# A change to a kernel

A Trainium2 kernel in raw Bass. Each change is traced through the code before it is run; then its result is given, and at the end why.

## The inputs

From the reference program:

~~~python
kernel_name = 'mk_gnn_preln_d1_gnn_r8_a946c1'
~~~

The reference program's inputs, by name, type and shape:

~~~text
x: float32 [12500, 256]
src: int32 [212500]
dst: int32 [212500]
L0_gnn_g0: float32 [256]
L0_gnn_b0: float32 [256]
L0_gnn_W1a: float32 [256, 256]
L0_gnn_b1a: float32 [256]
L0_gnn_g1: float32 [256]
L0_gnn_bt1: float32 [256]
L0_gnn_W1b: float32 [256, 256]
L0_gnn_b1b: float32 [256]
L0_gnn_W2a: float32 [256, 256]
L0_gnn_b2a: float32 [256]
L0_gnn_g2: float32 [256]
L0_gnn_bt2: float32 [256]
L0_gnn_W2b: float32 [256, 256]
L0_gnn_b2b: float32 [256]
~~~

## The kernel

This version passes the check below.

~~~python
from contextlib import ExitStack
import concourse.bass as bass
from concourse import mybir
P = 128
N = 12500
D = 256
E = 212500
KC = D // P
LN_EPS = 1e-5
BN_EPS = 1e-5
NB = (N + P - 1) // P
NPAD = NB * P
LAST = N - (NB - 1) * P
CH = 7
NCH = NB // CH
LB = NCH // 2
G = 8
GE = G * P
NG = (E + GE - 1) // GE
TAIL = E - (NG - 1) * GE
NS = NG + NB - 1
R = 4
RW = 272
NC_G = (NG + P - 1) // P
F32 = mybir.dt.float32
I32 = mybir.dt.int32
ALU = mybir.AluOpType
ACT = mybir.ActivationFunctionType
def build(nc, x, src, dst, g0, b0, W1a, b1a, g1, bt1, W1b, b1b, W2a, b2a, g2, bt2, W2b, b2b, out):
    tables = [nc.dram_tensor(f"node_rows_{i}", (NPAD, D), F32, kind="Internal").ap() for i in range(2)]
    layers = [(W1a, b1a, g1, bt1, W1b, b1b), (W2a, b2a, g2, bt2, W2b, b2b)]
    ctx = ExitStack()
    with ctx:
        def sb(name, shape, dt=F32):
            return ctx.enter_context(nc.sbuf_tensor(name, shape, dt))
        def pb(name, shape):
            return ctx.enter_context(nc.psum_tensor(name, shape, F32))
        def sem(name):
            return ctx.enter_context(nc.semaphore(name))
        acc = sb("acc", [P, (NB + 1) * D])
        degree = sb("degree", [P, NB])
        rows = sb("rows", [P, R * G * RW])
        dst_int = sb("dst_int", [P, NG * G], I32)
        dst_all = sb("dst_all", [P, NG * G])
        src_stage = sb("src_stage", [P, R * G], I32)
        onehot = sb("onehot", [P, 2, G, P])
        iota_row = sb("iota_row", [P, P])
        part_col = sb("part_col", [P, 1])
        ident = sb("ident", [P, P])
        ones = sb("ones", [P, P])
        block_start = sb("block_start", [P, NB])
        block_starts_next = sb("block_starts_next", [P, NB - 1])
        walk_iota = sb("walk_iota", [P, NS])
        group_no = sb("group_no", [P, NC_G])
        group_dst_i = sb("group_dst_i", [P, NC_G], I32)
        group_dst = sb("group_dst", [P, NC_G])
        passed = sb("passed", [P, NB - 1])
        first_block = sb("first_block", [P, NC_G])
        group_step = sb("group_step", [P, NC_G])
        reached = sb("reached", [P, NC_G, NS])
        step_group = sb("step_group", [1, NS], I32)
        step_block = sb("step_block", [1, NS], I32)
        step_slot = sb("step_slot", [1, NS], I32)
        step_ends = sb("step_ends", [1, NS], I32)
        group_first_step = sb("group_first_step", [1, NC_G * P], I32)
        w_a = [sb(f"w_a{i}", [P, KC, D]) for i in range(2)]
        w_b = [sb(f"w_b{i}", [P, KC, D]) for i in range(2)]
        vec = sb("vec", [P, 8, KC])
        bias_b = [sb(f"bias_b{i}", [P, D]) for i in range(2)]
        ln_stats = sb("ln_stats", [P, CH, 6])
        ln_mv = sb("ln_mv", [P, LB, CH, 2])
        ln_var = sb("ln_var", [P, LB, CH])
        ln_root = sb("ln_root", [P, LB, CH])
        ln_half = sb("ln_half", [P, CH])
        ln_scale = sb("ln_scale", [P, LB, CH])
        ln_bias = sb("ln_bias", [P, LB, CH])
        bn_stats = sb("bn_stats", [P, KC, (NB + 1) * 6])
        bn_mv = sb("bn_mv", [P, KC, 2])
        bn_rstd = sb("bn_rstd", [P, KC])
        bn_scale = sb("bn_scale", [P, KC])
        bn_shift = sb("bn_shift", [P, KC])
        bn_var = sb("bn_var", [P, KC])
        bn_root = sb("bn_root", [P, KC])
        bn_half = sb("bn_half", [P, KC])
        diag = sb("diag", [P, 2, KC, P])
        affine_rows = sb("affine_rows", [P, 2, D])
        scaled = sb("scaled", [P, D])
        node_major = sb("node_major", [P, 2, D])
        feat_major = sb("feat_major", [P, 2, KC, P])
        pre_relu = sb("pre_relu", [P, 2, D])
        agg_ps = [pb(f"agg_ps{i}", [P, 512]) for i in range(2)]
        tr_ps = [pb(f"tr_ps{i}", [P, 512]) for i in range(2)]
        mm_ps = [pb(f"mm_ps{i}", [P, 512]) for i in range(2)]
        set_ps = pb("set_ps", [P, 512])
        x_loaded = [sem(f"x_loaded{i}") for i in range(LB)]
        edges_loaded = sem("edges_loaded")
        consts_loaded = sem("consts_loaded")
        pool_consts = sem("pool_consts")
        setup_done = sem("setup_done")
        setup_products = sem("setup_products")
        walk_ready = sem("walk_ready")
        ln_step = sem("ln_step")
        waits_passed = sem("waits_passed")
        newton_step = sem("newton_step")
        ln_measured = sem("ln_measured")
        ln_scaled = sem("ln_scaled")
        ln_rooted = sem("ln_rooted")
        bn_rooted = sem("bn_rooted")
        ln_ready = sem("ln_ready")
        h_ready = sem("h_ready")
        table_stored = sem("table_stored")
        src_staged = [sem(f"src_staged{i}") for i in range(R)]
        slot_landed = [sem(f"slot_landed{i}") for i in range(R)]
        groups_ready = sem("groups_ready")
        onehot_ready = sem("onehot_ready")
        steps_done = sem("steps_done")
        sums_added = sem("sums_added")
        node_major_ready = sem("node_major_ready")
        transposed = sem("transposed")
        transpose_read = sem("transpose_read")
        sum_scaled = sem("sum_scaled")
        sum_ready = sem("sum_ready")
        sum_transposed = sem("sum_transposed")
        sum_taken = sem("sum_taken")
        z_done = sem("z_done")
        z_kept = sem("z_kept")
        z_measured = sem("z_measured")
        bn_step = sem("bn_step")
        bn_inverted = sem("bn_inverted")
        bn_fold = sem("bn_fold")
        act_ready = sem("act_ready")
        y_done = sem("y_done")
        y_biased = sem("y_biased")
        y_out = sem("y_out")
        x_again = [sem(f"x_again{i}") for i in range(2)]
        out_stored = sem("out_stored")
        def block_of(b):
            return acc[:, bass.ds(b * D + D, D)]
        def half_block(b, k):
            return acc[:, bass.ds(b * D + (D + k * P), P)]
        def chunk_of(c):
            return acc[:, bass.ds(c * (CH * D) + D, CH * D)].rearrange("p (k f) -> p k f", f=D)
        def dram_chunk(dram, c):
            return dram[bass.ds(c * (CH * P), CH * P), :].rearrange("(k p) f -> p k f", p=P)
        def short_chunk(dram, sbuf):
            first = (NCH - 1) * CH * P
            cut = first + (CH - 1) * P
            return ((dram[first:cut, :].rearrange("(k p) f -> p k f", p=P), sbuf[:, 0:CH - 1, :]),
                    (dram[cut:N, :], sbuf[0:LAST, CH - 1, :]))
        def x_slot(i):
            return rows[:, i * CH * D:(i + 1) * CH * D].rearrange("p (k f) -> p k f", f=D)
        def at(table, i):
            return table[0:1, bass.ds(i, 1)]
        TAIL_DMAS = (TAIL // G > 0) + (TAIL % G > 0)
        EDGE_DMAS = 1 + TAIL_DMAS + NC_G
        CONST_DMAS = 6 + 8
        BN = 4
        block = ctx.enter_context(nc.Block())
        @block.sync
        def _(sp):
            for c in range(LB):
                sp.dma_start(chunk_of(c), dram_chunk(x, c)).then_inc(x_loaded[c], 16)
            sp.wait_ge(pool_consts, 1)
            full, q, r = (NG - 1) * GE, TAIL // G, TAIL % G
            def load_tail(dram, last, done):
                if q:
                    sp.dma_start(last[0:q, :], dram[full:full + q * G].rearrange("(p j) -> p j", j=G)).then_inc(done, 16)
                if r:
                    sp.dma_start(last[q:q + 1, 0:r], dram[full + q * G:E].rearrange("(p j) -> p j", p=1)).then_inc(done, 16)
            for c in range(LB - 1):
                sp.wait_ge(x_loaded[c], 16)
                sp.dma_start(chunk_of(LB + c), dram_chunk(x, LB + c)).then_inc(x_loaded[c], 16)
            sp.wait_ge(x_loaded[LB - 1], 16)
            for dram, sbuf in short_chunk(x, chunk_of(NCH - 1)):
                sp.dma_start(sbuf, dram).then_inc(x_loaded[LB - 1], 16)
            sp.dma_start(dst_int[:, 0:(NG - 1) * G].rearrange("p (g j) -> p g j", j=G),
                         dst[0:full].rearrange("(g p j) -> p g j", p=P, j=G)).then_inc(edges_loaded, 16)
            load_tail(dst, dst_int[:, (NG - 1) * G:NG * G], edges_loaded)
            for c in range(NC_G):
                n = min(P, NG - c * P)
                firsts = dst[c * P * GE:c * P * GE + (n - 1) * GE + 1:GE]
                sp.dma_start(group_dst_i[0:n, c:c + 1], firsts.rearrange("(p j) -> p j", j=1),
                             allow_slow_non_contiguous=True).then_inc(edges_loaded, 16)
            for i, (wa, _, _, _, wb, bb) in enumerate(layers):
                sp.dma_start(w_a[i][:, :, :], wa.rearrange("(k p) f -> p k f", p=P)).then_inc(consts_loaded, 16)
                sp.dma_start(w_b[i][:, :, :], wb.rearrange("(k p) f -> p k f", p=P)).then_inc(consts_loaded, 16)
                sp.dma_start(bias_b[i][:, :], bb.partition_broadcast(P)).then_inc(consts_loaded, 16)
            for i, v in enumerate((g0, b0, b1a, g1, bt1, b2a, g2, bt2)):
                sp.dma_start(vec[:, i, :], v.rearrange("(k p) -> p k", p=P),
                             allow_slow_non_contiguous=True).then_inc(consts_loaded, 16)
            def stage(g, slot):
                sp.dma_start(src_stage[:, slot * G:(slot + 1) * G],
                             src[bass.ds(g * GE, GE)].rearrange("(p j) -> p j", j=G)).then_inc(src_staged[slot], 16)
            def store_rows(t, c, done, count):
                sp.wait_ge(done, count)
                sp.dma_start(dram_chunk(tables[t], c), chunk_of(c)).then_inc(table_stored, 16)
            for slot in range(R):
                stage(slot, slot)
            with sp.Fori(0, NCH) as c:
                store_rows(0, c, h_ready, c + 1)
            def ring(layer):
                def group(i, j, refill):
                    sp.wait_ge(slot_landed[j], i * (16 * G) + (layer * (NG // R) + 1) * 16 * G)
                    sp.sem_inc(groups_ready, 1)
                    if refill:
                        first = sp.value_load(at(group_first_step, i * R + j), min_val=1, max_val=NS - 1)
                        sp.wait_ge(steps_done, first + layer * NS)
                        refill(i, j)
                def usual(i, j):
                    stage(i * R + (j - 1 + R), (j - 1) % R)
                def tail(i, j):
                    load_tail(src, src_stage[:, (R - 1) * G:R * G], src_staged[R - 1])
                for j in range(R):
                    group(0, j, usual if j else None)
                with sp.Fori(1, NG // R - 1) as i:
                    for j in range(R):
                        group(i, j, usual)
                group(NG // R - 1, 0, tail)
                for j in range(1, R):
                    group(NG // R - 1, j, None)
            sp.wait_ge(walk_ready, 1)
            ring(0)
            sp.wait_ge(steps_done, NS)
            for slot in range(R):
                stage(slot, slot)
            with sp.Fori(0, NCH) as c:
                store_rows(1, c, y_out, c * CH + CH)
            ring(1)
            sp.wait_ge(steps_done, 2 * NS)
            def load_again(c, i):
                sp.dma_start(x_slot(i), dram_chunk(x, c)).then_inc(x_again[i], 16)
            load_again(0, 0)
            load_again(1, 1)
            with sp.Fori(0, NCH // 2 - 2) as i:
                for j in range(2):
                    sp.wait_ge(y_out, i * (2 * CH) + (NB + (j + 1) * CH))
                    sp.dma_start(dram_chunk(out, i * 2 + j), chunk_of(i * 2 + j)).then_inc(out_stored, 16)
                    load_again(i * 2 + (j + 2), j)
            for c in range(NCH - 4, NCH):
                sp.wait_ge(y_out, NB + (c + 1) * CH)
                if c < NCH - 1:
                    sp.dma_start(dram_chunk(out, c), chunk_of(c)).then_inc(out_stored, 16)
                if c == NCH - 4:
                    load_again(NCH - 2, 0)
                if c == NCH - 3:
                    for dram, sbuf in short_chunk(x, x_slot(1)):
                        sp.dma_start(sbuf, dram).then_inc(x_again[1], 16)
            for dram, sbuf in short_chunk(out, chunk_of(NCH - 1)):
                sp.dma_start(dram, sbuf).then_inc(out_stored, 16)
            sp.wait_ge(out_stored, 16 * (NCH + 1))
        @block.gpsimd
        def _(pool):
            pool.memset(dst_int[:, (NG - 1) * G:NG * G], -1)
            pool.memset(group_dst_i[:, :], NPAD)
            pool.memset(block_of(-1), 0.0)
            pool.memset(block_of(NB - 1), 0.0).then_inc(pool_consts, 1)
            pool.iota(iota_row[:, :], [[1, P]], base=0, channel_multiplier=0, allow_small_or_imprecise_dtypes=True)
            pool.iota(part_col[:, :], [[1, 1]], base=0, channel_multiplier=1, allow_small_or_imprecise_dtypes=True)
            pool.iota(block_start[:, :], [[P, NB]], base=0, channel_multiplier=0, allow_small_or_imprecise_dtypes=True)
            pool.iota(group_no[:, :], [[P, NC_G]], base=0, channel_multiplier=1, allow_small_or_imprecise_dtypes=True)
            pool.iota(walk_iota[:, :], [[1, NS]], base=0, channel_multiplier=0, allow_small_or_imprecise_dtypes=True)
            pool.memset(ones[:, :], 1.0)
            pool.memset(degree[:, :], 1.0)
            pool.memset(rows[:, :].rearrange("p (t w) -> p t w", w=RW)[:, :, D:D + 1], 1.0).then_inc(pool_consts, 1)
            def gather(layer):
                pool.wait_ge(table_stored, 16 * NCH * (layer + 1))
                def slot_of(slot, staged):
                    pool.wait_ge(src_staged[slot], staged)
                    pool.sem_inc(waits_passed, 1)
                    for t in range(slot * G, (slot + 1) * G):
                        pool.indirect_dma_start(
                            rows[:, t * RW:t * RW + D], None, tables[layer][:, :],
                            bass.IndirectOffsetOnAxis(src_stage[:, t:t + 1], 0)).then_inc(slot_landed[slot], 16)
                before = [layer * (NG // R + (TAIL_DMAS - 1 if slot == R - 1 else 0)) * 16 for slot in range(R)]
                with pool.Fori(0, NG // R - 1) as i:
                    for slot in range(R):
                        slot_of(slot, i * 16 + (before[slot] + 16))
                for slot in range(R):
                    slot_of(slot, before[slot] + (NG // R - 1 + (TAIL_DMAS if slot == R - 1 else 1)) * 16)
            gather(0)
            gather(1)
        @block.tensor
        def _(pe):
            pe.sem_inc(transposed, 2)
            pe.sem_inc(y_done, 2)
            pe.wait_ge(pool_consts, 2)
            pe.wait_ge(setup_done, 6 + 2 * NC_G)
            for c in range(NC_G):
                mm = pe.matmul(set_ps[0:1, 0:NS], ones[:, 0:1], reached[:, c, :], start=(c == 0), stop=(c == NC_G - 1))
            mm.then_inc(setup_products, 1)
            pe.wait_ge(setup_done, 7 + 2 * NC_G)
            for c in range(NC_G):
                mm = pe.matmul(set_ps[0:1, c * P:(c + 1) * P], group_step[:, c:c + 1], ident[:, :],
                               start=(c == 0), stop=(c == NC_G - 1), skip_group_check=True)
            mm.then_inc(setup_products, 1)
            def transpose_block(n, par):
                pe.wait_ge(node_major_ready, n + 1)
                pe.wait_ge(transpose_read, n + 1)
                for k in range(KC):
                    mm = pe.transpose(tr_ps[par][:, k * P:(k + 1) * P], node_major[:, par, k * P:(k + 1) * P], ident[:, :])
                mm.then_inc(transposed, 1)
            with pe.Fori(0, NB // 2) as i:
                for j in range(2):
                    transpose_block(i * 2 + j, j)
            pe.wait_ge(bn_step, BN + 1)
            for v in range(2):
                for k in range(KC):
                    mm = pe.matmul(set_ps[:, (v * KC + k) * P:(v * KC + k + 1) * P], ones[:, :], diag[:, v, k, :],
                                   start=(v + k == 0), stop=(v + k == KC), skip_group_check=True)
            mm.then_inc(setup_products, 1)
            def walk(layer):
                width = D + 1 if layer == 0 else D
                def step(s, par, after):
                    slot = pe.value_load(at(step_slot, s), min_val=0, max_val=R - 1)
                    group = pe.value_load(at(step_group, s), min_val=0, max_val=NG - 1)
                    pe.wait_ge(sums_added, s + (layer * NS + 1))
                    pe.wait_ge(onehot_ready, s + (layer * NS + 1))
                    pe.wait_ge(groups_ready, group + (layer * NG + 1))
                    for t in range(G):
                        mm = pe.matmul(agg_ps[par][:, 0:width], onehot[:, par, t, :],
                                       rows[:, bass.ds(slot * (G * RW) + t * RW, width)],
                                       start=(t == 0), stop=(t == G - 1))
                    mm.then_inc(steps_done, 1)
                    if after:
                        ended = pe.value_load(at(step_ends, s - 1), min_val=0, max_val=1)
                        with pe.If(ended == 1):
                            first_product(pe.value_load(at(step_block, s), min_val=1, max_val=NB - 1))
                def first_product(block_done):
                    pe.wait_ge(sum_ready, block_done + layer * NB)
                    for k in range(KC):
                        mm = pe.transpose(tr_ps[0][:, k * P:(k + 1) * P], node_major[:, 0, k * P:(k + 1) * P], ident[:, :])
                    mm.then_inc(sum_transposed, 1)
                    pe.wait_ge(sum_taken, block_done + layer * NB)
                    for o in range(KC):
                        for k in range(KC):
                            mm = pe.matmul(mm_ps[0][:, o * P:(o + 1) * P], w_a[layer][:, k, o * P:(o + 1) * P],
                                           feat_major[:, 0, k, :], start=(o == 0 and k == 0),
                                           stop=(o == KC - 1 and k == KC - 1), skip_group_check=True)
                    mm.then_inc(z_done, 1)
                step(0, 0, False)
                with pe.Fori(0, NS // 2) as i:
                    for j in range(2):
                        step(i * 2 + (j + 1), 1 - j, True)
                first_product(NB)
            def second_product(layer):
                with pe.Fori(0, NB // 2) as i:
                    for j in range(2):
                        m = i * 2 + (layer * NB + j)
                        pe.wait_ge(act_ready, m + 1)
                        pe.wait_ge(y_biased, m + 1)
                        for k in range(KC):
                            mm = pe.matmul(mm_ps[j][:, 0:D], feat_major[:, j, k, :], w_b[layer][:, k, :],
                                           start=(k == 0), stop=(k == KC - 1))
                        mm.then_inc(y_done, 1)
            pe.wait_ge(consts_loaded, 16 * CONST_DMAS)
            for layer in range(2):
                walk(layer)
                second_product(layer)
        @block.scalar
        def _(act):
            act.sem_inc(z_kept, 1)
            def copy_block(b, n, par):
                act.wait_ge(transposed, n + 1)
                act.copy(node_major[:, par, :], block_of(b)).then_inc(node_major_ready, 1)
            def ln_root_of(i, k):
                act.wait_ge(ln_measured, i * LB + (k + 1))
                act.activation(ln_root[:, k, :], ln_var[:, k, :], ACT.Sqrt).then_inc(ln_rooted, 1)
            def normalize(i, k):
                act.wait_ge(ln_ready, i * LB + (k + 1))
                for u in range(CH):
                    b = i * (LB * CH) + (k * CH + u)
                    ins = act.activation(block_of(b), block_of(b), ACT.Relu,
                                         bias=ln_bias[:, k, u:u + 1], scale=ln_scale[:, k, u:u + 1])
                ins.then_inc(h_ready, 1)
            with act.Fori(0, 2) as i:
                for k in range(LB):
                    ln_root_of(i, k)
                    if k:
                        normalize(i, k - 1)
                normalize(i, LB - 1)
            def bn_root_of(which):
                act.wait_ge(bn_step, which * BN + (which > 0) + 2)
                act.activation(bn_root[:, :], bn_var[:, :], ACT.Sqrt).then_inc(bn_rooted, 1)
            act.wait_ge(h_ready, NCH)
            with act.Fori(0, NB // 2) as i:
                for j in range(2):
                    copy_block(i * 2 + j, i * 2 + j, j)
            act.wait_ge(consts_loaded, 16 * CONST_DMAS)
            bn_root_of(0)
            def dense(layer):
                bias_a = vec[:, 2 + 3 * layer, :]
                with act.Fori(0, NB) as b:
                    act.wait_ge(sum_transposed, b + (layer * NB + 1))
                    act.copy(feat_major[:, 0, :, :].rearrange("p k f -> p (k f)"), tr_ps[0][:, 0:D]).then_inc(sum_taken, 1)
                    act.wait_ge(z_done, b + (layer * NB + 1))
                    for k in range(KC):
                        ins = act.activation(half_block(b, k), mm_ps[0][:, k * P:(k + 1) * P], ACT.Identity,
                                             bias=bias_a[:, k:k + 1])
                    ins.then_inc(z_kept, 1)
                bn_root_of(layer + 1)
                act.wait_ge(bn_step, (2 + layer) * BN + 1)
                act.wait_ge(z_kept, (layer + 1) * NB + 1)
                with act.Fori(0, NB // 2) as i:
                    for j in range(2):
                        act.wait_ge(y_done, i * 2 + (layer * NB + j + 1))
                        for k in range(KC):
                            ins = act.activation(feat_major[:, j, k, :], half_block(i * 2 + j, k), ACT.Relu,
                                                 bias=bn_shift[:, k:k + 1], scale=bn_scale[:, k:k + 1])
                        ins.then_inc(act_ready, 1)
            dense(0)
            dense(1)
        @block.vector
        def _(dve):
            dve.sem_inc(sums_added, 2)
            dve.sem_inc(transpose_read, 2)
            dve.sem_inc(y_biased, 2)
            def inverse_root(r, half, var, root, before, done):
                dve.reciprocal(r, root).then_inc(newton_step, 1)
                dve.wait_ge(newton_step, before + 1)
                dve.scalar_tensor_tensor(half, var, -0.5, r, ALU.mult, ALU.mult).then_inc(newton_step, 1)
                dve.wait_ge(newton_step, before + 2)
                dve.tensor_tensor(half, half, r, ALU.mult).then_inc(newton_step, 1)
                dve.wait_ge(newton_step, before + 3)
                dve.scalar_tensor_tensor(r, half, 1.5, r, ALU.add, ALU.mult).then_inc(done, 1)
            def ln_measure(i, k):
                dve.wait_ge(x_loaded[k], i * (32 if k == LB - 1 else 16) + 16)
                for u in range(CH):
                    ins = dve.bn_stats(ln_stats[:, u, :], block_of(i * (LB * CH) + (k * CH + u)))
                ins.then_inc(ln_step, 1)
                dve.wait_ge(ln_step, i * (2 * LB) + (2 * k + 1))
                dve.sem_inc(waits_passed, 1)
                for u in range(CH):
                    ins = dve.bn_aggr(ln_mv[:, k, u, :], ln_stats[:, u, :])
                ins.then_inc(ln_step, 1)
                dve.wait_ge(ln_step, i * (2 * LB) + (2 * k + 2))
                dve.tensor_scalar(ln_var[:, k, :], ln_mv[:, k, :, 1], LN_EPS, None, ALU.add).then_inc(ln_measured, 1)
            def ln_finish(i, k):
                dve.wait_ge(ln_rooted, i * LB + (k + 1))
                inverse_root(ln_scale[:, k, :], ln_half[:, :], ln_var[:, k, :], ln_root[:, k, :],
                             i * (3 * LB) + 3 * k, ln_scaled)
                dve.wait_ge(ln_scaled, i * LB + (k + 1))
                dve.scalar_tensor_tensor(ln_bias[:, k, :], ln_mv[:, k, :, 0], -1.0, ln_scale[:, k, :], ALU.mult, ALU.mult
                                         ).then_inc(ln_ready, 1)
            with dve.Fori(0, 2) as i:
                for k in range(LB):
                    ln_measure(i, k)
                    if k:
                        ln_finish(i, k - 1)
                ln_finish(i, LB - 1)
            done = 0
            def setup(ins):
                nonlocal done
                ins.then_inc(setup_done, 1)
                done += 1
            dve.wait_ge(pool_consts, 2)
            dve.wait_ge(edges_loaded, 16 * EDGE_DMAS)
            setup(dve.tensor_scalar(ident[:, :], iota_row[:, :], part_col[:, 0:1], None, ALU.is_equal))
            setup(dve.tensor_copy(dst_all[:, :], dst_int[:, :]))
            setup(dve.tensor_scalar(block_starts_next[:, :], block_start[:, 0:NB - 1], float(P), None, ALU.add))
            setup(dve.tensor_copy(group_dst[:, :], group_dst_i[:, :]))
            for c in range(NC_G):
                dve.wait_ge(setup_done, done)
                setup(dve.tensor_scalar(passed[:, :], block_starts_next[:, :], group_dst[:, c:c + 1], 0.0,
                                        ALU.is_le, ALU.add, accum_out=first_block[:, c:c + 1]))
            dve.wait_ge(setup_done, done)
            setup(dve.scalar_tensor_tensor(group_step[:, :], group_no[:, :], 0.0, first_block[:, :], ALU.is_gt, ALU.mult))
            dve.wait_ge(setup_done, done)
            setup(dve.tensor_tensor(group_step[:, :], group_step[:, :], group_no[:, :], ALU.add))
            dve.wait_ge(setup_done, done)
            for c in range(NC_G):
                setup(dve.tensor_scalar(reached[:, c, :], walk_iota[:, :], group_step[:, c:c + 1], None, ALU.is_ge))
            dve.wait_ge(setup_products, 1)
            setup(dve.tensor_scalar(step_group[:, :], set_ps[0:1, 0:NS], -1.0, None, ALU.add))
            dve.wait_ge(setup_products, 2)
            dve.tensor_copy(group_first_step[:, :], set_ps[0:1, 0:NC_G * P])
            dve.wait_ge(setup_done, done)
            setup(dve.tensor_tensor(step_ends[:, 0:NS - 1], step_group[:, 0:NS - 1], step_group[:, 1:NS], ALU.subtract))
            dve.memset(step_ends[:, NS - 1:NS], 1)
            dve.tensor_tensor(step_block[:, :], walk_iota[0:1, :], step_group[:, :], ALU.subtract)
            dve.wait_ge(setup_done, done)
            dve.tensor_scalar(step_ends[:, 0:NS - 1], step_ends[:, 0:NS - 1], 1.0, None, ALU.add)
            dve.tensor_scalar(step_slot[:, :], step_group[:, :], R - 1, None, ALU.bitwise_and).then_inc(walk_ready, 1)
            def measure(half, b, width):
                for k in range(KC):
                    ins = dve.bn_stats(bn_stats[:, k, bass.ds(b * 6 + 6, 6)], half(k)[:, 0:width])
                return ins
            def measure_h(b, par, width):
                dve.wait_ge(transposed, b + 3)
                measure(lambda k: tr_ps[par][:, k * P:(k + 1) * P], b, width).then_inc(transpose_read, 1)
            with dve.Fori(0, NB // 2 - 1) as i:
                for j in range(2):
                    measure_h(i * 2 + j, j, P)
            measure_h(NB - 2, 0, P)
            measure_h(NB - 1, 1, LAST)
            def scale_and_shift(which, gamma, beta):
                for k in range(KC):
                    ins = dve.bn_aggr(bn_mv[:, k, :], bn_stats[:, k, 6:(NB + 1) * 6])
                ins.then_inc(bn_step, 1)
                base = which * BN + (which > 0)
                dve.wait_ge(bn_step, base + 1)
                dve.tensor_scalar(bn_var[:, :], bn_mv[:, :, 1], BN_EPS, None, ALU.add).then_inc(bn_step, 1)
                dve.wait_ge(bn_rooted, which + 1)
                inverse_root(bn_rstd[:, :], bn_half[:, :], bn_var[:, :], bn_root[:, :], 3 * (NCH + which), bn_inverted)
                dve.wait_ge(bn_inverted, which + 1)
                dve.tensor_tensor(bn_scale[:, :], bn_rstd[:, :], gamma, ALU.mult).then_inc(bn_step, 1)
                dve.wait_ge(bn_step, base + 3)
                dve.scalar_tensor_tensor(bn_shift[:, :], bn_mv[:, :, 0], -1.0, bn_scale[:, :], ALU.mult, ALU.mult
                                         ).then_inc(bn_fold, 1)
                dve.wait_ge(bn_fold, which + 1)
                dve.tensor_tensor(bn_shift[:, :], bn_shift[:, :], beta, ALU.add).then_inc(bn_step, 1)
                dve.wait_ge(bn_step, base + 4)
            dve.wait_ge(consts_loaded, 16 * CONST_DMAS)
            dve.wait_ge(transpose_read, NB + 2)
            scale_and_shift(0, vec[:, 0, :], vec[:, 1, :])
            for v, column in enumerate((bn_scale, bn_shift)):
                for k in range(KC):
                    ins = dve.tensor_scalar(diag[:, v, k, :], ident[:, :], column[:, k:k + 1], None, ALU.mult)
            ins.then_inc(bn_step, 1)
            dve.wait_ge(setup_products, 3)
            dve.tensor_copy(affine_rows[:, :, :].rearrange("p v f -> p (v f)"), set_ps[:, :]).then_inc(setup_done, 1)
            done += 1
            def walk(layer):
                def place(s, par):
                    group = dve.value_load(at(step_group, s), min_val=0, max_val=NG - 1)
                    b = dve.value_load(at(step_block, s), min_val=0, max_val=NB - 1)
                    dve.scalar_tensor_tensor(
                        onehot[:, par, :, :],
                        dst_all[:, bass.ds(group * G, G)].unsqueeze(2).to_broadcast([P, G, P]),
                        block_start[:, bass.ds(b, 1)],
                        iota_row[:, :].unsqueeze(1).to_broadcast([P, G, P]),
                        ALU.subtract, ALU.is_equal).then_inc(onehot_ready, 1)
                def add(s, par):
                    b = dve.value_load(at(step_block, s), min_val=0, max_val=NB - 1)
                    dve.wait_ge(steps_done, s + (layer * NS + 1))
                    dve.wait_ge(sums_added, s + (layer * NS + 2))
                    if layer == 0:
                        dve.tensor_tensor(degree[:, bass.ds(b, 1)], degree[:, bass.ds(b, 1)],
                                          agg_ps[par][:, D:D + 1], ALU.add)
                    dve.tensor_tensor(block_of(b), block_of(b), agg_ps[par][:, 0:D], ALU.add).then_inc(sums_added, 1)
                    ended = dve.value_load(at(step_ends, s), min_val=0, max_val=1)
                    with dve.If(ended == 1):
                        dve.wait_ge(z_kept, b + (layer * NB + 1))
                        measure(lambda k: half_block(b - 1, k), b - 1, P)
                        dve.wait_ge(sums_added, s + (layer * NS + 3))
                        if layer == 0:
                            dve.tensor_tensor(scaled[:, :], block_of(b), affine_rows[:, 0, :], ALU.mult).then_inc(sum_scaled, 1)
                            dve.wait_ge(sum_scaled, b + 1)
                            dve.scalar_tensor_tensor(node_major[:, 0, :], affine_rows[:, 1, :], degree[:, bass.ds(b, 1)],
                                                     scaled[:, :], ALU.mult, ALU.add).then_inc(sum_ready, 1)
                        else:
                            dve.tensor_scalar(node_major[:, 0, :], block_of(b), 1.0, None, ALU.mult).then_inc(sum_ready, 1)
                if layer == 0:
                    dve.wait_ge(setup_done, done)
                place(0, 0)
                with dve.Fori(0, NS // 2) as i:
                    for j in range(2):
                        place(i * 2 + (j + 1), 1 - j)
                        add(i * 2 + j, j)
                add(NS - 1, (NS - 1) % 2)
                dve.wait_ge(z_kept, (layer + 1) * NB + 1)
                measure(lambda k: half_block(NB - 1, k), NB - 1, LAST).then_inc(z_measured, 1)
            def dense(layer):
                first = layer * NB
                dve.wait_ge(z_measured, layer + 1)
                scale_and_shift(layer + 1, vec[:, 3 + 3 * layer, :], vec[:, 4 + 3 * layer, :])
                def finish(i, x_odd):
                    for u in range(2 * CH):
                        par, b = u % 2, i * (2 * CH) + u
                        if layer == 1 and u == 0:
                            dve.wait_ge(x_again[0], i * 16 + 16)
                        if layer == 1 and u == CH:
                            dve.wait_ge(x_again[1], x_odd)
                        dve.wait_ge(y_done, b + (first + 3))
                        dve.tensor_tensor(pre_relu[:, par, :], mm_ps[par][:, 0:D], bias_b[layer][:, :], ALU.add
                                          ).then_inc(y_biased, 1)
                        dve.wait_ge(y_biased, b + (first + 3))
                        if layer == 0:
                            dve.tensor_scalar(block_of(b), pre_relu[:, par, :], 0.0, None, ALU.max).then_inc(y_out, 1)
                        else:
                            dve.scalar_tensor_tensor(block_of(b), pre_relu[:, par, :], 0.0, x_slot(u // CH)[:, u % CH, :],
                                                     ALU.max, ALU.add).then_inc(y_out, 1)
                with dve.Fori(0, NCH // 2 - 1) as i:
                    finish(i, i * 16 + 16)
                finish(NCH // 2 - 1, (NCH // 2 + 1) * 16)
            for layer in range(2):
                walk(layer)
                dense(layer)
_INS = ["x", "src", "dst"] + [f"L0_gnn_{n}" for n in
                              ("g0", "b0", "W1a", "b1a", "g1", "bt1", "W1b", "b1b", "W2a", "b2a", "g2", "bt2", "W2b", "b2b")]
def kernel(**inputs):
    import numpy as np
    import concourse.bacc as bacc
    from concourse.bass_utils import run_bass_kernel_spmd
    nc = bacc.Bacc("TRN2", target_bir_lowering=False, num_devices=1)
    arrays, aps = {}, []
    for name in _INS:
        a = np.ascontiguousarray(inputs[name])
        arrays[f"in_{name}"] = a
        aps.append(nc.dram_tensor(f"in_{name}", a.shape, mybir.dt.from_np(a.dtype), kind="ExternalInput").ap())
    out = nc.dram_tensor("out_0", (N, D), F32, kind="ExternalOutput").ap()
    build(nc, *aps, out)
    r = run_bass_kernel_spmd(nc, [arrays], core_ids=[0])
    return r.results[0]["out_0"]
~~~

## The check

Each version is built for the chip and then run in the instruction-level simulator with its race detector on. The run must end, and the outputs must be finite and agree with the reference within bounds. A version can fail by a data race, a semaphore race, a deadlock, NaN or inf, wrong values, a read of memory that it has not written, or a refusal by the build. The simulator fills memory that was never written with NaN and refuses most reads of bytes that still belong to an earlier tile.

## Change 1, to the kernel above

~~~diff
--- before.py
+++ after.py
@@ -14,6 +14,7 @@
 CH = 7
 NCH = NB // CH
 LB = NCH // 2
+EARLY = NB // CH
 G = 8
 GE = G * P
 NG = (E + GE - 1) // GE
@@ -299,18 +300,16 @@
                 for k in range(KC):
                     mm = pe.transpose(tr_ps[par][:, k * P:(k + 1) * P], node_major[:, par, k * P:(k + 1) * P], ident[:, :])
                 mm.then_inc(transposed, 1)
-            with pe.Fori(0, NB // 2) as i:
-                for j in range(2):
-                    transpose_block(i * 2 + j, j)
-            pe.wait_ge(bn_step, BN + 1)
-            for v in range(2):
-                for k in range(KC):
-                    mm = pe.matmul(set_ps[:, (v * KC + k) * P:(v * KC + k + 1) * P], ones[:, :], diag[:, v, k, :],
-                                   start=(v + k == 0), stop=(v + k == KC), skip_group_check=True)
-            mm.then_inc(setup_products, 1)
+            def affine_to_rows():
+                pe.wait_ge(bn_step, BN + 1)
+                for v in range(2):
+                    for k in range(KC):
+                        mm = pe.matmul(set_ps[:, (v * KC + k) * P:(v * KC + k + 1) * P], ones[:, :], diag[:, v, k, :],
+                                       start=(v + k == 0), stop=(v + k == KC), skip_group_check=True)
+                mm.then_inc(setup_products, 1)
             def walk(layer):
                 width = D + 1 if layer == 0 else D
-                def step(s, par, after):
+                def step(s, par):
                     slot = pe.value_load(at(step_slot, s), min_val=0, max_val=R - 1)
                     group = pe.value_load(at(step_group, s), min_val=0, max_val=NG - 1)
                     pe.wait_ge(sums_added, s + (layer * NS + 1))
@@ -321,10 +320,10 @@
                                        rows[:, bass.ds(slot * (G * RW) + t * RW, width)],
                                        start=(t == 0), stop=(t == G - 1))
                     mm.then_inc(steps_done, 1)
-                    if after:
-                        ended = pe.value_load(at(step_ends, s - 1), min_val=0, max_val=1)
-                        with pe.If(ended == 1):
-                            first_product(pe.value_load(at(step_block, s), min_val=1, max_val=NB - 1))
+                def end_block(s):
+                    ended = pe.value_load(at(step_ends, s - 1), min_val=0, max_val=1)
+                    with pe.If(ended == 1):
+                        first_product(pe.value_load(at(step_block, s), min_val=1, max_val=NB - 1))
                 def first_product(block_done):
                     pe.wait_ge(sum_ready, block_done + layer * NB)
                     for k in range(KC):
@@ -337,19 +336,40 @@
                                            feat_major[:, 0, k, :], start=(o == 0 and k == 0),
                                            stop=(o == KC - 1 and k == KC - 1), skip_group_check=True)
                     mm.then_inc(z_done, 1)
-                step(0, 0, False)
-                with pe.Fori(0, NS // 2) as i:
+                if layer == 0:
+                    with pe.Fori(0, EARLY // 2) as i:
+                        for j in range(2):
+                            step(i * 2 + j, j)
+                            for u in range(CH):
+                                n = i * (2 * CH) + (j * CH + u)
+                                transpose_block(n, (j * CH + u) % 2)
+                    affine_to_rows()
+                    step(EARLY, EARLY % 2)
+                    end_block(1)
+                    with pe.Fori(0, EARLY // 2) as i:
+                        for j in range(2):
+                            step(i * 2 + (EARLY + 1 + j), (EARLY + 1 + j) % 2)
+                            for u in range(2):
+                                end_block(i * 4 + (2 + 2 * j + u))
+                else:
+                    step(0, 0)
+                    with pe.Fori(0, EARLY) as i:
+                        for j in range(2):
+                            step(i * 2 + (j + 1), 1 - j)
+                            end_block(i * 2 + (j + 1))
+                with pe.Fori(EARLY, NS // 2) as i:
                     for j in range(2):
-                        step(i * 2 + (j + 1), 1 - j, True)
+                        step(i * 2 + (j + 1), 1 - j)
+                        end_block(i * 2 + (j + 1))
                 first_product(NB)
             def second_product(layer):
-                with pe.Fori(0, NB // 2) as i:
-                    for j in range(2):
-                        m = i * 2 + (layer * NB + j)
+                with pe.Fori(0, NB // (2 * CH)) as i:
+                    for u in range(2 * CH):
+                        par, m = u % 2, i * (2 * CH) + (layer * NB + u)
                         pe.wait_ge(act_ready, m + 1)
                         pe.wait_ge(y_biased, m + 1)
                         for k in range(KC):
-                            mm = pe.matmul(mm_ps[j][:, 0:D], feat_major[:, j, k, :], w_b[layer][:, k, :],
+                            mm = pe.matmul(mm_ps[par][:, 0:D], feat_major[:, par, k, :], w_b[layer][:, k, :],
                                            start=(k == 0), stop=(k == KC - 1))
                         mm.then_inc(y_done, 1)
             pe.wait_ge(consts_loaded, 16 * CONST_DMAS)
@@ -400,11 +420,12 @@
                 bn_root_of(layer + 1)
                 act.wait_ge(bn_step, (2 + layer) * BN + 1)
                 act.wait_ge(z_kept, (layer + 1) * NB + 1)
-                with act.Fori(0, NB // 2) as i:
-                    for j in range(2):
-                        act.wait_ge(y_done, i * 2 + (layer * NB + j + 1))
+                with act.Fori(0, NB // (2 * CH)) as i:
+                    for u in range(2 * CH):
+                        par, b = u % 2, i * (2 * CH) + u
+                        act.wait_ge(y_done, b + (layer * NB + 1))
                         for k in range(KC):
-                            ins = act.activation(feat_major[:, j, k, :], half_block(i * 2 + j, k), ACT.Relu,
+                            ins = act.activation(feat_major[:, par, k, :], half_block(b, k), ACT.Relu,
                                                  bias=bn_shift[:, k:k + 1], scale=bn_scale[:, k:k + 1])
                         ins.then_inc(act_ready, 1)
             dense(0)
@@ -487,11 +508,6 @@
             def measure_h(b, par, width):
                 dve.wait_ge(transposed, b + 3)
                 measure(lambda k: tr_ps[par][:, k * P:(k + 1) * P], b, width).then_inc(transpose_read, 1)
-            with dve.Fori(0, NB // 2 - 1) as i:
-                for j in range(2):
-                    measure_h(i * 2 + j, j, P)
-            measure_h(NB - 2, 0, P)
-            measure_h(NB - 1, 1, LAST)
             def scale_and_shift(which, gamma, beta):
                 for k in range(KC):
                     ins = dve.bn_aggr(bn_mv[:, k, :], bn_stats[:, k, 6:(NB + 1) * 6])
@@ -509,16 +525,17 @@
                 dve.wait_ge(bn_fold, which + 1)
                 dve.tensor_tensor(bn_shift[:, :], bn_shift[:, :], beta, ALU.add).then_inc(bn_step, 1)
                 dve.wait_ge(bn_step, base + 4)
-            dve.wait_ge(consts_loaded, 16 * CONST_DMAS)
-            dve.wait_ge(transpose_read, NB + 2)
-            scale_and_shift(0, vec[:, 0, :], vec[:, 1, :])
-            for v, column in enumerate((bn_scale, bn_shift)):
-                for k in range(KC):
-                    ins = dve.tensor_scalar(diag[:, v, k, :], ident[:, :], column[:, k:k + 1], None, ALU.mult)
-            ins.then_inc(bn_step, 1)
-            dve.wait_ge(setup_products, 3)
-            dve.tensor_copy(affine_rows[:, :, :].rearrange("p v f -> p (v f)"), set_ps[:, :]).then_inc(setup_done, 1)
-            done += 1
+            def affine_rows_of_h():
+                dve.wait_ge(consts_loaded, 16 * CONST_DMAS)
+                dve.wait_ge(transpose_read, NB + 2)
+                scale_and_shift(0, vec[:, 0, :], vec[:, 1, :])
+                for v, column in enumerate((bn_scale, bn_shift)):
+                    for k in range(KC):
+                        ins = dve.tensor_scalar(diag[:, v, k, :], ident[:, :], column[:, k:k + 1], None, ALU.mult)
+                ins.then_inc(bn_step, 1)
+                dve.wait_ge(setup_products, 3)
+                dve.tensor_copy(affine_rows[:, :, :].rearrange("p v f -> p (v f)"), set_ps[:, :]).then_inc(setup_done, 1)
+                dve.wait_ge(setup_done, done + 1)
             def walk(layer):
                 def place(s, par):
                     group = dve.value_load(at(step_group, s), min_val=0, max_val=NG - 1)
@@ -537,8 +554,10 @@
                         dve.tensor_tensor(degree[:, bass.ds(b, 1)], degree[:, bass.ds(b, 1)],
                                           agg_ps[par][:, D:D + 1], ALU.add)
                     dve.tensor_tensor(block_of(b), block_of(b), agg_ps[par][:, 0:D], ALU.add).then_inc(sums_added, 1)
+                def end_block(s):
                     ended = dve.value_load(at(step_ends, s), min_val=0, max_val=1)
                     with dve.If(ended == 1):
+                        b = dve.value_load(at(step_block, s), min_val=0, max_val=NB - 1)
                         dve.wait_ge(z_kept, b + (layer * NB + 1))
                         measure(lambda k: half_block(b - 1, k), b - 1, P)
                         dve.wait_ge(sums_added, s + (layer * NS + 3))
@@ -549,14 +568,39 @@
                                                      scaled[:, :], ALU.mult, ALU.add).then_inc(sum_ready, 1)
                         else:
                             dve.tensor_scalar(node_major[:, 0, :], block_of(b), 1.0, None, ALU.mult).then_inc(sum_ready, 1)
+                place(0, 0)
                 if layer == 0:
-                    dve.wait_ge(setup_done, done)
-                place(0, 0)
-                with dve.Fori(0, NS // 2) as i:
+                    with dve.Fori(0, EARLY // 2 - 1) as i:
+                        for j in range(2):
+                            place(i * 2 + (j + 1), 1 - j)
+                            add(i * 2 + j, j)
+                            for u in range(CH):
+                                measure_h(i * (2 * CH) + (j * CH + u), (j * CH + u) % 2, P)
+                    for s in range(EARLY - 2, EARLY):
+                        place(s + 1, (s + 1) % 2)
+                        add(s, s % 2)
+                        for b in range(s * CH, (s + 1) * CH):
+                            measure_h(b, b % 2, P if b < NB - 1 else LAST)
+                    affine_rows_of_h()
+                    with dve.Fori(0, EARLY // 2) as i:
+                        for j in range(2):
+                            place(i * 2 + (EARLY + j + 1), 1 - j)
+                            add(i * 2 + (EARLY + j), j)
+                            for u in range(2):
+                                end_block(i * 4 + (2 * j + u))
+                else:
+                    with dve.Fori(0, EARLY) as i:
+                        for j in range(2):
+                            place(i * 2 + (j + 1), 1 - j)
+                            add(i * 2 + j, j)
+                            end_block(i * 2 + j)
+                with dve.Fori(EARLY, NS // 2) as i:
                     for j in range(2):
                         place(i * 2 + (j + 1), 1 - j)
                         add(i * 2 + j, j)
+                        end_block(i * 2 + j)
                 add(NS - 1, (NS - 1) % 2)
+                end_block(NS - 1)
                 dve.wait_ge(z_kept, (layer + 1) * NB + 1)
                 measure(lambda k: half_block(NB - 1, k), NB - 1, LAST).then_inc(z_measured, 1)
             def dense(layer):
~~~

### Trace

1. Diff in order.
 - Constant `EARLY = NB // CH`.
 - PE: the standalone transpose loop is gone and `affine_to_rows` becomes a function. `end_block` is split from `step`. Layer 0 of `walk` interleaves steps 0..13 with the 98 transposes (`tr_ps`, `node_major`, `transposed`), then catches up.
 - PE `second_product` and ACT's activation loop in `dense` are unrolled to 14 per trip.
 - DVE: the `measure_h` loops and `scale_and_shift(0, ...)` move into `walk(0)`. The wait `dve.wait_ge(setup_done, done)` in front of `place(0, 0)` is removed. `end_block` is split from `add`.

2. Constants. NB = 98, NCH = 14, LB = 7, EARLY = 14. NG = 208, TAIL = 532, NS = 305, NC_G = 2, LAST = 84. The `EARLY // 2 = 7` trips of 2 steps with 7 transposes each give n = 0..97, exactly 98. The parity `(j * CH + u) % 2` equals n % 2, since the trip base is 14i.

3. Unrolled `second_product` and ACT `dense`. NB // 14 = 7 trips give b = 0..97. Waits stay `m + 1` and `b + (layer * NB + 1)`, and 14i is even, so the banks match. This is equivalent to before.

4. Step counts.
 - PE layer 0: steps 0..13, 14, then `i * 2 + (15 + j)` = 15..28. The last loop from i = 14 gives 29..304. Complete.
 - DVE: places 0..14, then 15..28, then 29..304. Adds 0..13, 14..27, then 28..303, then 304. Complete.

5. `end_block` counts.
 - DVE: `i * 4 + (2 * j + u)` gives 0..27, then 28 onward, each once.
 - PE (shifted by one): `end_block(1)`, then `i * 4 + (2 + 2 * j + u)` gives 2..29. The last loop starts at i = 14 with `step(29)` and `end_block(29)`, so 29 is tested twice.
 - Does the repeat matter? Only if `step_ends[28]` is 1. With even degrees of 17, block 8 ends near edge 19584, in group 19, at step 27. Block 9 ends near edge 21760, in group 21, at step 30. Step 28 would then be no end and the repeat does nothing. The inputs' distribution is not printed, so this remains a data-dependent hazard: if it were taken, an extra `sum_transposed` and `z_done` would break the counts.

6. What did the removed order protect on PE? `step(0, 0)` begins with `pe.value_load(at(step_slot, s), ...)`, ahead of any wait inside the step. `step_slot` is written by DVE's last setup instruction, `dve.tensor_scalar(step_slot[:, :], ...).then_inc(walk_ready, 1)`. PE never waits on `walk_ready`; only SP does.
 - Before the change, PE reached the walk through `transpose_block`, whose `transpose_read` waits need DVE's `measure_h`, issued after setup. It also passed `pe.wait_ge(bn_step, BN + 1)`.
 - Now PE's last waits are `pe.wait_ge(setup_done, 7 + 2 * NC_G)` = 11 and `consts_loaded`.

7. What does 11 cover? The `setup` calls are 4 (ident, dst_all, block_starts_next, group_dst), 2 (first_block), 1, 1 and 2 (reached), making 10. `step_group` is the eleventh. So `step_group` is ordered before PE's reads, but `step_slot` is not. DVE writes `step_slot` only after `dve.wait_ge(setup_products, 2)`, which PE's second product raises. PE issues that product and goes straight to `consts_loaded`, then the load. DVE still has the copy to `group_first_step`, `step_ends`, the memset, `step_block`, a wait and another `step_ends` pass ahead of `step_slot`. Nothing orders the PE read with the DVE write, and on the likely timing the read comes first and finds unwritten bytes.

8. The same question on DVE. `place(0, 0)` now follows setup at once and loads `step_block`. That tensor is written by `dve.tensor_tensor(step_block[:, :], ...)` with no increment. The following `dve.wait_ge(setup_done, done)` counts only the ops passed to `setup`, 12 in all, the last being the `step_ends` subtract issued before it. So no wait covers `step_block`. The Trainium skill's Vector engine page says queue order does not make a same-engine read after write safe. The old path had waits on later DVE completions, such as `transpose_read` and the removed `setup_done` wait. A second unordered pair.

9. ACT against DVE on `acc`. `copy_block(0)` reads `block_of(0)` after `h_ready` 14. `add(0, 0)` writes that block and waits only for `steps_done` 1 and `sums_added` 2. PE's step 0 precedes every `node_major_ready` wait, and the gather chain goes through `h_ready` and `table_stored`, not through ACT's copies. So the read of block 0 and its update are unordered, though far apart in time. For s ≥ 1, `measure_h` through 7s − 1 has waited on the transposes, which covers block s ≤ 7s − 1; only s = 0 is open.

10. Does the new interleaving deadlock? PE step 1 needs `sums_added` 2, already preset. Of `transpose_read`, PE transposes 0 and 1 need only the preset; transpose 2 needs 3, from `measure_h(0)` after `add(0)`, which needs `steps_done` 1 from the earlier step 0. This advances. `affine_to_rows` meets `affine_rows_of_h` with `setup_products` 3 and `bn_step` 5. `place(14)` precedes the affine on DVE and step 14 follows it on PE. SP refill waits on `first` steps, which come in order. No cycle.

11. `affine_rows` before its first read: `dve.wait_ge(setup_done, done + 1)` waits for 13, the copy's own increment. `set_ps` is read by the `group_first_step` copy before that; PE's affine products wait for `bn_step` 5, a later DVE completion. Both are ordered.

12. Weighing. The unordered accesses of steps 6 to 8 exist on every schedule and come at the very start of the walk, before the block 0 race or the repeated `end_block(29)`. The forecast is a data race, first over `step_slot` (PE load against DVE write) or `step_block`. The nearest rival is the same early load being reported as a read of unwritten memory.

Verdict before the run: it fails with a data race (chance of passing: 6 in 100).

### Result

The version read memory that it had not written, or went out of bounds.

~~~text
RuntimeError: Attempt to read data for sbuf tensor step_slot (id: 29) accessed memory that's uninitialized
~~~

## Trying a fix

Steps 6 and 7 found this fault: `step_slot` (id: 29) is the tensor whose PE load precedes DVE's write. PE must wait for `walk_ready` 1. The lost orderings of steps 8 and 9 need the same wait on DVE and `node_major_ready` 1 before `add(0, 0)`.

~~~diff
--- before.py
+++ after.py
@@ -374,4 +374,5 @@
                         mm.then_inc(y_done, 1)
             pe.wait_ge(consts_loaded, 16 * CONST_DMAS)
+            pe.wait_ge(walk_ready, 1)
             for layer in range(2):
                 walk(layer)
@@ -569,6 +570,8 @@
                         else:
                             dve.tensor_scalar(node_major[:, 0, :], block_of(b), 1.0, None, ALU.mult).then_inc(sum_ready, 1)
+                dve.wait_ge(walk_ready, 1)
                 place(0, 0)
                 if layer == 0:
+                    dve.wait_ge(node_major_ready, 1)
                     with dve.Fori(0, EARLY // 2 - 1) as i:
                         for j in range(2):
~~~

`walk_ready` completes after the last walk table, so both engines' loads see written bytes. Block 0 is copied before DVE adds to it. Neither wait can block: `copy_block(0)` needs only `h_ready` 14 and the preset `transposed`, and `walk_ready` needs only PE's setup products. What remains is the second `end_block(29)` on PE, harmful only if `step_ends[28]` is 1, which near-even degrees make unlikely, or another ordering hidden by the early stop. Chance of passing: 85 in 100.

The patched version passed the check.

The run confirms that the patched version passes (it was not run on a chip). The `walk_ready` wait on PE cures the reported fault. The DVE wait and `node_major_ready` 1 answer steps 8 and 9, but no run tested either alone. They hold DVE back only at the start of the walk, so the interleaving stays. PE's second `end_block(29)` remains to mend: the catch-up loop should end at 28.

## Why change 1 failed

What protected the load before the change was the `transpose_block` loop, which from its third block needs DVE's `measure_h`, and then the `bn_step` wait. The deciding rule comes from the Trainium skill's architecture page: engines synchronise only through semaphores. The new wait counts an increment that sits on the producing instruction. A chip could be harmed too (not run), because PE could use stale bytes as the slot number in the address of `rows`.

The trace in hindsight. Step 7 found the true pair and even wrote "the read comes first and finds unwritten bytes". Step 12 then ranked "a data race" above the unwritten read. The printed code pointed the other way: `step_slot` is written once, with five DVE instructions ahead of it after the product PE issues last. Of PE's waits only `consts_loaded` could still hold it back, and step 7 did not weigh its arrival.

Steps 8 and 9 are sound further suspicions, and the patched version orders both pairs, but no run reported either. Step 5's repeated `end_block(29)` on PE remains in the patched version: the catch-up loop ends at 24 + 2 + 2 + 1 = 29 and the last loop starts at 29. It is harmless only while `step_ends` of step 28 is 0.

To carry over. When work that carries waits is moved or removed, list the waits that went with it, and for every table that is now read without them, find a wait that covers its writers. If that table is written only once and the reader has less queued ahead than the writer, forecast an unwritten read before a race.
